# A change to a kernel

A Trainium2 kernel in Tile. Each change is traced through the code before it is run; then its result is given, and at the end why.

## The inputs

From the reference program:

~~~python
kernel_name = 'mk_decoder_preln_d4_seqx_r8_7e2dc1'
~~~

The reference program's inputs, by name, type and shape:

~~~text
x: float32 [4, 256, 128]
ctx_1024: float32 [4, 256, 128]
itok_BxS_0_511: int32 [4, 256]
L0_attn_W_Q: float32 [8, 128, 16]
L0_attn_W_K: float32 [8, 128, 16]
L0_attn_W_V: float32 [8, 128, 16]
L0_attn_W_G: float32 [128, 128]
L0_attn_W_O: float32 [128, 128]
L0_attn_gn_weight: float32 [128]
L0_attn_gn_bias: float32 [128]
L0_xattn_w_q: float32 [128, 128]
L0_xattn_w_kv: float32 [128, 16]
L0_xattn_w_concat: float32 [128, 128]
L0_ffn_router_w: float32 [16, 128]
L0_ffn_gate_up_proj: float32 [16, 128, 256]
L0_ffn_down_proj: float32 [16, 128, 128]
L0_ffn_shared_gate_w: float32 [512, 128]
L0_ffn_shared_up_w: float32 [512, 128]
L0_ffn_shared_down_w: float32 [128, 512]
L1_attn_q: float32 [128]
L1_attn_k: float32 [128]
L1_attn_log_decay: float32 [16]
L1_attn_norm_weight: float32 [128]
L1_attn_o_w: float32 [128, 128]
L1_xattn_w_kv_comp: float32 [128, 32]
L1_xattn_w_q_down: float32 [128, 48]
L1_xattn_w_q_up: float32 [48, 1024]
L1_xattn_w_q_rope: float32 [48, 1024]
L1_xattn_w_k_up: float32 [32, 1024]
L1_xattn_w_k_rope: float32 [32, 64]
L1_xattn_w_v_up: float32 [32, 1024]
L1_xattn_w_out: float32 [1024, 128]
L1_ffn_router_indices: int32 [256, 2]
L1_ffn_routing_weights: float32 [256, 8]
L1_ffn_gate_up_proj: float32 [8, 128, 256]
L1_ffn_gate_up_proj_bias: float32 [8, 256]
L1_ffn_down_proj: float32 [8, 128, 128]
L1_ffn_down_proj_bias: float32 [8, 128]
L2_attn_Wq: float32 [128, 128]
L2_attn_bq: float32 [128]
L2_attn_Wk: float32 [128, 128]
L2_attn_bk: float32 [128]
L2_attn_Wv: float32 [128, 128]
L2_attn_bv: float32 [128]
L2_attn_Wo: float32 [128, 128]
L2_attn_bo: float32 [128]
L2_xattn_Wq: float32 [128, 128]
L2_xattn_bq: float32 [128]
L2_xattn_Wk: float32 [128, 128]
L2_xattn_bk: float32 [128]
L2_xattn_Wv: float32 [128, 128]
L2_xattn_bv: float32 [128]
L2_xattn_Wo: float32 [128, 128]
L2_xattn_bo: float32 [128]
L2_ffn_ln1_w: float32 [128]
L2_ffn_ln1_b: float32 [128]
L2_ffn_w1: float32 [512, 128]
L2_ffn_b1: float32 [512]
L2_ffn_ln2_w: float32 [512]
L2_ffn_ln2_b: float32 [512]
L2_ffn_w2: float32 [128, 512]
L2_ffn_b2: float32 [128]
L3_attn_Wq: float32 [128, 1024]
L3_attn_bq: float32 [1024]
L3_attn_Wk: float32 [128, 1024]
L3_attn_bk: float32 [1024]
L3_attn_Wv: float32 [128, 1024]
L3_attn_bv: float32 [1024]
L3_attn_Wo: float32 [1024, 128]
L3_attn_bo: float32 [128]
L3_xattn_Wq: float32 [128, 128]
L3_xattn_bq: float32 [128]
L3_xattn_Wk: float32 [128, 128]
L3_xattn_bk: float32 [128]
L3_xattn_Wv: float32 [128, 128]
L3_xattn_bv: float32 [128]
L3_xattn_ln_g: float32 [128]
L3_xattn_ln_b: float32 [128]
L3_xattn_Wo: float32 [128, 128]
L3_xattn_bo: float32 [128]
L3_ffn_shared_up: float32 [512, 128]
L3_ffn_shared_gate: float32 [512, 128]
L3_ffn_shared_down: float32 [128, 512]
L3_ffn_routed_up: float32 [7, 512, 128]
L3_ffn_routed_gate: float32 [7, 512, 128]
L3_ffn_routed_down: float32 [7, 128, 512]
L3_ffn_router_w: float32 [7, 128]
~~~

## The kernel

This version passes the check below. Parts that the changes do not touch are left out, as marked.

~~~python
import math
from contextlib import ExitStack
import numpy as np
import concourse.bass as bass
import concourse.tile as tile
from concourse import mybir
from concourse._compat import with_exitstack
from concourse.masks import make_causal_mask, make_identity
F32 = mybir.dt.float32
F32R = mybir.dt.float32r
BF16 = mybir.dt.bfloat16
I32 = mybir.dt.int32
U32 = mybir.dt.uint32
AF = mybir.ActivationFunctionType
ALU = mybir.AluOpType
AX = mybir.AxisListType
P = 128
# ... lines 18 to 25 stand in the diff
    def add(self, name, a):
        a = np.asarray(a, np.float32)
        n = int(np.prod(a.shape[1:]))
        self.at[name] = (self.cols, a.shape)
        self.parts.append((self.cols, n, a))
        self.cols += n
    def array(self):
        out = np.zeros((P, self.cols), np.float32)
        for c, n, a in self.parts:
            out[: a.shape[0], c : c + n] = a.reshape(a.shape[0], n)
        return out
    def view(self, t, name):
        c, shape = self.at[name]
        v = t[: shape[0], c : c + int(np.prod(shape[1:]))]
        if len(shape) == 3:
            v = v.rearrange("p (a b) -> p a b", a=shape[1])
        elif len(shape) == 4:
            v = v.rearrange("p (a b c) -> p a b c", a=shape[1], b=shape[2])
        return v
def slots(w, heads, slot):
    w = np.asarray(w)
    w = w.reshape(w.shape[0], heads, -1)
    out = np.zeros((w.shape[0], heads, slot), w.dtype)
    out[:, :, : w.shape[2]] = w
    return out.reshape(w.shape[0], heads * slot)
def fourfold(w, heads):
    w = np.asarray(w)
    w = w.reshape(w.shape[0], heads, 1, 8)
    return np.broadcast_to(w, (w.shape[0], heads, 4, 8)).reshape(w.shape[0], heads * 32)
LOW_Q = np.tile(np.repeat([0.0, 1.0, 0.0, 1.0], 8), 4).reshape(P, 1).astype(np.float32)
LOW_K = np.tile(np.repeat([0.0, 0.0, 1.0, 1.0], 8), 4).reshape(P, 1).astype(np.float32)
def by_group(w):
    return np.ascontiguousarray(w.reshape(-1, P, w.shape[1]).transpose(1, 0, 2))
# ... lines 59 to 62 left out
def swap_pairs(w):
    return w.reshape(*w.shape[:-1], -1, 2)[..., ::-1].reshape(w.shape)
def xpos_tables():
    dh, half = 16, 8
    pos = np.arange(S, dtype=np.float64)
# ... lines 68 to 72 left out
    for sc in (scale, 1.0 / scale):
# ... lines 74 to 76 left out
        out.append(t.reshape(P, 2, S).astype(np.float32))
# ... lines 78 to 100 left out
def pack(a):
    s = {}
    q = s["L0A"] = Slab()
    for n in "QK":
        w = a[f"L0_attn_W_{n}"].transpose(1, 0, 2)
        q.add(n, slots(w, 8, 32).reshape(P, 2, P))
        q.add(n + "s", slots(swap_pairs(w), 8, 32).reshape(P, 2, P))
# ... lines 108 to 114 stand in the diff
    q.add("tQ", tq)
    q.add("tK", tk)
    decay = decay_table()
# ... lines 118 to 120 left out
    q = s["L0X"] = Slab()
# ... lines 122 to 126 left out
    q = s["C8"] = Slab()
# ... lines 128 to 137 left out
    al = np.zeros((4, 32, 4, S))
    slope = alibi_slopes().reshape(4, 4) * math.sqrt(8.0)
    for g in range(4):
        al[:, 2 * g : 2 * g + 2, g] = 1.0
        al[:, 8:10, g] = -slope[g][:, None, None] * np.arange(S)
    q = s["C8a"] = Slab()
    q.add("al", al.reshape(P, 4, S))
    m = s["M"] = Slab()
    m.add("iota", rows(np.arange(16)))
    m.add("r0", a["L0_ffn_router_w"].T)
    m.add("r3", a["L3_ffn_router_w"].T)
# ... lines 149 to 154 stand in the diff
        q.add("g", gu[4 * i : 4 * i + 4, :, :P].transpose(1, 0, 2))
        q.add("u", gu[4 * i : 4 * i + 4, :, P:].transpose(1, 0, 2))
        q.add("d", dn[4 * i : 4 * i + 4].transpose(1, 0, 2))
    def shared(name, g, u, d):
# ... lines 159 to 162 left out
    shared("L0F4", a["L0_ffn_shared_gate_w"], a["L0_ffn_shared_up_w"], a["L0_ffn_shared_down_w"])
    q = s["L1A"] = Slab()
# ... lines 165 to 170 left out
    q = s["L1K"] = Slab()
# ... lines 172 to 176 left out
    q = s["L1X"] = Slab()
# ... lines 178 to 183 left out
    q = s["L1Xa"] = Slab()
    q.add("qu", paired(a["L1_xattn_w_q_up"], 48))
    q.add("ku", paired(a["L1_xattn_w_k_up"], 32))
    q = s["L1Xb"] = Slab()
# ... lines 188 to 200 left out
    for n in ("attn", "xattn"):
        q = s["L2A" if n == "attn" else "L2X"] = Slab()
# ... lines 203 to 211 left out
    q = s["L2F"] = Slab()
    for n in ("b1", "ln2_w", "ln2_b"):
        q.add(n, rows(a["L2_ffn_" + n]))
    q = s["L2Fw"] = Slab()
# ... lines 216 to 219 left out
    for x in "qkv":
        q = s["L3A" + x] = Slab()
        q.add(x, a[f"L3_attn_W{x}"].reshape(P, 8, P))
    q = s["L3Ao"] = Slab()
    q.add("o", by_group(a["L3_attn_Wo"]))
    q = s["L3X"] = Slab()
    for x in "qkvo":
# ... lines 227 to 230 left out
    shared("L3F7", a["L3_ffn_shared_gate"], a["L3_ffn_shared_up"], a["L3_ffn_shared_down"])
    for e in range(7):
        shared(f"L3F{e}", a["L3_ffn_routed_gate"][e], a["L3_ffn_routed_up"][e], a["L3_ffn_routed_down"][e])
# ... lines 234 to 242 left out
def interleaved(*threads):
    live = [[0.0, i, g] for i, g in enumerate(threads)]
    while live:
# ... lines 246 to 251 left out
def tile_decoder(ctx: ExitStack, tc: tile.TileContext, slabs, dram, out):
    nc = tc.nc
    const = ctx.enter_context(tc.tile_pool(name="const", bufs=1))
    wts = ctx.enter_context(tc.tile_pool(name="wts", bufs=SLOTS))
    work = ctx.enter_context(tc.tile_pool(name="work", bufs=1))
    small = ctx.enter_context(tc.tile_pool(name="small", bufs=2))
    psum = ctx.enter_context(tc.tile_pool(name="psum", bufs=2, space=bass.MemoryType.PSUM))
# ... lines 259 to 265 left out
    class Weights:
        def __init__(self, name, tile, cuts=()):
            self.slab, self.t = slabs[name], tile
            n = self.slab.cols
            for c0, c1 in zip((0, *cuts), (*cuts, n)):
                nc.sync.dma_start(self.t[:, c0:c1], dram[name][:, c0:c1])
        def __getitem__(self, name):
            return self.slab.view(self.t, name)
# ... lines 274 to 297 stand in the diff
        t = const.tile([P, 4, P], F32, tag=f"x{hf}", name=f"x{hf}")
# ... lines 299 to 315 stand in the diff
    make_identity(nc, ident)
    ident16 = const.tile([P, P], BF16, tag="ident16", name="ident16")
    nc.vector.tensor_copy(ident16, ident)
    tri = const.tile([P, P], F32, tag="tri", name="tri")
    make_causal_mask(nc, tri, NEG)
    ones = const.tile([P, P], F32, tag="ones", name="ones")
    nc.gpsimd.memset(ones, 1.0)
    mhalf = const.tile([P, 1], F32, tag="mhalf", name="mhalf")
# ... lines 324 to 333 stand in the diff
            return work.tile(list(shape), dtype, tag=f"{tag}{hf}", bufs=2, name=f"{name}_{hf}")
        def gt(name, shape, dtype=F32):
            return work.tile(list(shape), dtype, tag=f"gt{hf}", bufs=2, name=f"{name}_{hf}")
        def one(tag, name, shape=(P, 4, P), bufs=1):
            return work.tile(list(shape), F32, tag=f"{tag}{hf}", bufs=bufs, name=f"{name}_{hf}")
        def sm(name, shape, dtype=F32):
            tag = f"sm{'x'.join(map(str, shape[1:]))}{dtype}_{hf}"
            return small.tile(list(shape), dtype, tag=tag, name=f"{name}_{hf}")
        def ps(name, shape=(P, 512), dtype=F32):
            return psum.tile(list(shape), dtype, tag="ps", name=f"{name}_{hf}")
        def sc_tile(name):
            return psum.tile([P, 2, 512], F32, tag="sc", name=f"{name}_{hf}")
        def av_tile(name, shape=(P, 512)):
            return psum.tile(list(shape), F32, tag=f"av{hf}", bufs=1, name=f"{name}_{hf}")
        def rsqrt(var, eps, scale=1.0):
            o = sm("ri", list(var.shape))
            nc.vector.tensor_scalar(o, var, scale, eps, ALU.mult, ALU.add)
            nc.gpsimd.tensor_tensor(o, o, mhalf.to_broadcast(list(var.shape)), ALU.pow)
# ... lines 352 to 369 left out
        def normalised(tiles=4):
# ... lines 371 to 373 left out
            yT = one("yT", "yT", (P, 512), 2)
            evac(yT[:, : tiles * P], pt)
            return yT
        def add_bias(bo):
            nc.gpsimd.tensor_tensor(x, x, bo.unsqueeze(1).to_broadcast([P, 4, P]), ALU.add)
        def add_batch(b, po):
            c = slice(2 * (b % 2), 2 * (b % 2) + 2)
            nc.vector.tensor_tensor(x[:, c, :], po, x[:, c, :], ALU.add)
        def batch(yT, b):
            return yT[:, (b % 2) * S : (b % 2 + 1) * S]
# ... lines 384 to 391 left out
        def retention():
            w, tb, dec = ring["L0A"], ring["L0T"], [ring["L0D0"], ring["L0D1"]]
            yT = normalised()
# ... lines 395 to 405 left out
            def project(b):
                qk = {}
                for n in "QK":
                    r = big("qt" if n == "Q" else "kt", f"r{n}{b}", [P, 2, S])
                    for g in range(2):
                        pq = ps(f"p{n}{b}_{g}", (P, 2, S))
                        nc.tensor.matmul(pq[:, 0, :], w[n][:, g, :], batch(yT, b), start=True, stop=True)
                        nc.tensor.matmul(pq[:, 1, :], w[n + "s"][:, g, :], batch(yT, b), start=True, stop=True)
                        m = t2(f"m{n}{b}_{g}", (P, 2, S))
# ... lines 415 to 418 left out
                for c in range(2):
                    nc.tensor.matmul(pv[:, c, :], batch(yT, b)[:, c * P : (c + 1) * P], w["V"], start=True, stop=True)
                v = big("v", f"rv{b}", [P, 2, P])
                evac(v, pv)
                return qk["Q"], qk["K"], v
            def scores(b, hp, f):
                q, k, _ = f
                sc = sc_tile(f"rs{b}_{hp}")
# ... lines 427 to 435 left out
                s = t4(f"rp{b}_{hp}", [P, 2, 3 * P])
# ... lines 437 to 441 left out
            def product(b, hp, f, s):
                v = f[2]
                if hp == 0:
                    ys[b] = av_tile(f"ry{b}", (P, 2, P))
                y = ys[b]
                for i in range(2):
                    h = slice((2 * hp + i) * 16, (2 * hp + i + 1) * 16)
                    nc.tensor.matmul(y[:, 0, h], s[:, i, 0:P], v[:, 0, h], start=True, stop=True)
                    nc.tensor.matmul(y[:, 1, h], s[:, i, P : 2 * P], v[:, 0, h], start=True, stop=False)
                    nc.tensor.matmul(y[:, 1, h], s[:, i, 2 * P : 3 * P], v[:, 1, h], start=False, stop=True)
                if hp == 3:
                    finish(b, y)
            def finish(b, y):
# ... lines 455 to 458 left out
                yc = t2(f"yc{b}", (P, 16, 16))
                nc.vector.tensor_tensor(yc, y3, mean.unsqueeze(2).to_broadcast([P, 16, 16]), ALU.subtract)
                sq = t2(f"sq{b}", (P, 16, 16))
# ... lines 462 to 465 left out
                yn = t2(f"yn{b}", (P, 2, P))
# ... lines 467 to 473 left out
                o = t2(f"ro{b}", (P, S))
                nc.vector.tensor_scalar(o, pt, gwb[:, 0:1], gwb[:, 1:2], ALU.mult, ALU.add)
# ... lines 476 to 482 stand in the diff
            yield 5
            waiting = None
            for b in batches:
                for hp in range(4):
                    s = scores(b, hp, f)
                    if waiting is not None:
                        product(*waiting)
                    waiting = (b, hp, f, s)
# ... lines 491 to 502 stand in the diff
            for n in ("lq", "lk", "lo", "sel", "one"):
                c8[n] = const.tile(
                    list(w[n].shape), F32R if n in ("sel", "one") else F32, tag=f"c8{n}", name=f"c8{n}"
                )
                nc.vector.tensor_copy(c8[n], w[n])
            ring.done("C8")
            c8["nm"] = []
            for i in range(2):
                m = const.tile([P, 2, P], F32R, tag=f"c8nm{i}", name=f"c8nm{i}")
                z = t2(f"c8z{i}", (P, 2, 4, 32))
# ... lines 513 to 515 left out
                c8["nm"].append(m)
        def halves(out, v, low, bias, low_bias):
            h = t2("half", v.shape, F32R)
            if bias is None:
                nc.scalar.activation(h, v, AF.Identity, scale=low)
                nc.vector.tensor_tensor(out, v, h.bitcast(F32), ALU.subtract)
            else:
                nc.scalar.activation(h, v, AF.Identity, scale=low, bias=low_bias)
                nc.vector.scalar_tensor_tensor(out, v, bias, h.bitcast(F32), ALU.add, ALU.subtract)
        def alibi8():
            w = ring["C8a"]
            al = shared["c8"]["al"] = const.tile([P, 4, S], F32R, tag="luT", name="al")
            for g in range(0, 4, 2):
                halves(al[:, g : g + 2, :], w["al"][:, g : g + 2, :], shared["c8"]["lo"], None, None)
            ring.done("C8a")
        def values8(name, heads):
            v = big("v", name, [P, 2, heads, 32])
            nc.gpsimd.memset(v, 0.0)
            nc.gpsimd.memset(v[:, :, :, 8:9], 1.0)
            return v
        def attention8(stage, pre, values, wo, causal=False):
            c8 = shared["c8"]
            f, vs, nmT, mx, ots, avs = {}, {}, {}, {}, {}, {}
            def first(b, u):
                q, k = f[b]
                g, r0 = u // 2, u % 2 * 2
                sc = sc_tile(f"{stage}sa{b}_{u}")
                if u == 0:
                    mx[b] = sm("mx8", [P, 2, 4, 4])
                for qc in range(2):
                    nk = (qc + 1) * P if causal else S
                    for i in range(2):
                        r = slice(32 * (r0 + i), 32 * (r0 + i) + 32)
                        o = sc[:, i, qc * S : qc * S + nk]
                        nc.tensor.matmul(
                            o, q(g)[r, qc * P : (qc + 1) * P], k(g)[r, :nk], start=True, stop=not causal
                        )
                        if causal:
                            nc.tensor.matmul(o, c8["one"][r, :], c8["al"][r, g, :nk], start=False, stop=True)
                if causal:
# ... lines 556 to 569 left out
                if u == 7:
                    m = c8["nm"][hf]
# ... lines 572 to 580 left out
                    pt = ps(f"{stage}nt{b}", (P, S))
                    for c in range(2):
                        nc.tensor.transpose(pt[:, c * P : (c + 1) * P], m[:, c, :].bitcast(F32), ident)
                    t = gt(f"{stage}nm{b}", [P, S], F32R)
                    nc.scalar.copy(t, pt)
                    nmT[b] = t
            def second(b, u):
                q, k = f[b]
                g, r0 = u // 2, u % 2 * 2
                sc = sc_tile(f"{stage}sb{b}_{u}")
                p = t4(f"{stage}p{b}_{u}", [P, 2, 2, S])
                for i in range(2):
                    r = slice(32 * (r0 + i), 32 * (r0 + i) + 32)
                    if causal:
                        for kc in range(2):
                            q0 = kc * P
                            o = sc[:, i, kc * S + q0 : kc * S + S]
                            nc.tensor.matmul(
                                o, c8["al"][r, g, kc * P : (kc + 1) * P], nmT[b][r, q0:], start=True, stop=False
# ... lines 600 to 632 left out
            def product(b, u, p):
                v = vs[b]
                g, r0 = u // 2, u % 2 * 2
                if u % 4 == 0:
                    avs[b] = av_tile(f"{stage}av{b}_{g}", (P, 2, S))
                if u == 0:
                    ots[b] = big("ot", f"{stage}o{b}", [P, 4, S])
                av = avs[b]
                for kc in range(2):
                    q0 = kc * P if causal else 0
                    for i in range(2):
                        r = 32 * (r0 + i)
                        nc.tensor.matmul(
                            av[r : r + 32, g % 2, q0:],
                            v(2 * u + i, kc),
                            p[:, i, kc, q0:],
                            start=(kc == 0),
                            stop=(kc == 1),
                        )
                if u % 4 == 3:
                    evac(ots[b][:, g - 1 : g + 1, :], av)
            def finish(b):
                ot = ots.pop(b)
                on = t2(f"{stage}on{b}", (P, 2, P))
                for c in range(2):
                    pt = ps(f"{stage}ot{b}_{c}", (P, 4, P))
                    for g in range(4):
                        nc.tensor.transpose(pt[:, g, :], ot[:, g, c * P : (c + 1) * P], ident)
# ... lines 661 to 669 left out
                pt = transposed(on, 2, f"{stage}oT{b}")
                o = t2(f"{stage}of{b}", (P, S))
                evac(o, pt)
                po = ps(f"{stage}po{b}", (P, 2, P))
                for c in range(2):
                    nc.tensor.matmul(po[:, c, :], o[:, c * P : (c + 1) * P], wo, start=True, stop=True)
                add_batch(b, po)
            f[batches[0]] = pre(batches[0])
# ... lines 678 to 680 left out
            for s in range(n + lead + 1):
                if s < n:
                    b, u = batches[s // 8], s % 8
                    first(b, u)
                    if s == 3:
                        yield 0.7
                        f[batches[1]] = pre(batches[1])
                        yield 2
                j = s - lead
                if 0 <= j < n:
                    b = batches[j // 8]
                    if j % 8 == 0:
                        vs[b] = values(b)
                    waiting.append((b, j % 8, second(b, j % 8)))
                if j >= 1:
                    done = waiting.pop(0)
                    product(*done)
                    if done[1] == 7:
                        yield 1
                        finish(done[0])
                yield 0.7 * (s < n) + 1.2 * (j >= 0)
        def cross0():
            w, c8 = ring["L0X"], shared["c8"]
            yT = normalised()
            yield 4
            def pre(b):
                qt = big("qt", f"xq{b}", [P, 4, S], F32R)
                per_group(
                    w["q"], batch(yT, b), 4, lambda g, pq: halves(qt[:, g : g + 2, :], pq, c8["lq"], None, None)
# ... lines 710 to 712 left out
                kt = big("kt", f"xk{b}", [P, S], F32R)
                halves(kt, pk, c8["lk"], None, None)
                return lambda g: qt[:, g, :], lambda g: kt
            def values(b):
                pv = ps(f"xpv{b}", (P, 2, 8))
                for c in range(2):
                    nc.tensor.matmul(pv[:, c, :], context(b)[:, c * P : (c + 1) * P], w["v"], start=True, stop=True)
                v = values8(f"xv{b}", 1)
                nc.vector.tensor_copy(v[:, :, 0, 0:8], pv)
                return lambda h, kc: v[:, kc, 0, :]
            yield from attention8("x0", pre, values, w["o"])
            ring.done("L0X")
        def heads16(stage, slab, causal, cross):
            w, c8 = ring[slab], shared["c8"]
            if causal and "al" not in c8:
                alibi8()
            yT = normalised()
            add_bias(w["bo"])
            yield 4
            def source(b):
                return context(b) if cross else batch(yT, b)
            def pre(b):
                qt = big("qt", f"{stage}q{b}", [P, 4, S], F32R)
                kt = big("kt", f"{stage}k{b}", [P, 4, S], F32R)
                def use(t, n):
                    def to(g, pq):
                        for j in range(2):
                            i = slice(g + j, g + j + 1)
                            halves(t[:, g + j, :], pq[:, j, :], c8["l" + n], w["b" + n][:, i], w["l" + n][:, i])
                    return to
                per_group(w["q"], batch(yT, b), 4, use(qt, "q"))
                per_group(w["k"], source(b), 4, use(kt, "k"))
                return lambda g: qt[:, g, :], lambda g: kt[:, g, :]
            def values(b):
                pv = ps(f"{stage}pv{b}", (P, 2, P))
                for c in range(2):
                    nc.tensor.matmul(pv[:, c, :], source(b)[:, c * P : (c + 1) * P], w["v"], start=True, stop=True)
                v = values8(f"{stage}v{b}", 16)
                for c in range(2):
                    nc.vector.tensor_tensor(
                        v[:, c, :, 0:8],
                        pv[:, c, :].rearrange("p (h d) -> p h d", d=8),
                        w["bv"].rearrange("p (h d) -> p h d", d=8),
                        ALU.add,
                    )
# ... lines 758 to 774 stand in the diff
            pt = transposed(o.rearrange("p (t q) -> p t q", q=P), 4, "fT")
            nc.vector.tensor_tensor(x, pt.rearrange("p (t q) -> p t q", q=P), x, ALU.add)
# ... lines 777 to 783 stand in the diff
            pt = ps("cT")
            for t in range(4):
                nc.tensor.transpose(pt[:n, t * P : (t + 1) * P], cw[:, t, :], ident)
            cT = one("y", "cT", (P, 512))
            evac(cT[:n, :], pt[:n, :])
            return cT
        def experts0():
            yT = normalised()
            yield 4
            pl = ps("lg", (P, 4, 16))
            for t in range(4):
                nc.tensor.matmul(pl[:, t, :], yT[:, t * P : (t + 1) * P], wM["r0"], start=True, stop=True)
# ... lines 796 to 808 left out
            for t in range(4):
                nc.vector.tensor_scalar(
                    cw[:, t, :], wM["iota"], ixf[:, t : t + 1], sg[:, t : t + 1], ALU.is_equal, ALU.mult
# ... lines 812 to 836 stand in the diff
            e = sm("le", [P, 1])
            nc.vector.tensor_scalar(e, w["ld"], -1.0, 80.0, ALU.mult, ALU.min)
            nc.scalar.activation(e, e, AF.Exp)
# ... lines 840 to 845 left out
            nc.tensor.matmul(pq, w["same"], qk, start=True, stop=True)
            nc.vector.tensor_copy(cols[:, 0:1], pq)
            nc.vector.tensor_tensor(cols[:, 1:2], pq, w["nw"], ALU.mult)
            shared["lin"] = lam, cols
        def linear():
            w = ring["L1A"]
            if "lin" not in shared:
                linear_prepare(w)
            lam, cols = shared["lin"]
            yT = normalised()
            yield 4
            s = t2("ls", (P, 2, S))
            for b in range(2):
                nc.vector.tensor_tensor_scan(s[:, b, :], lam, yT[:, b * S : (b + 1) * S], 0.0, ALU.mult, ALU.add)
            s = s.rearrange("p b t -> p (b t)")
            sq = t2("lsq")
            nc.scalar.activation(sq, s, AF.Square, scale=cols[:, 0:1])
            o = t2("lo")
# ... lines 864 to 866 left out
            po = ps("lr", (P, 4, P))
# ... lines 868 to 870 left out
            for t in range(4):
                c = slice(t * P, (t + 1) * P)
                nc.tensor.matmul(po[:, t, :], o[:, c], w["o"], start=True, stop=True)
            rs = rsqrt(pm, 1e-6, 1.0 / D)
            for t in range(4):
                nc.vector.scalar_tensor_tensor(x[:, t, :], po[:, t, :], rs[:, t : t + 1], x[:, t, :], ALU.mult, ALU.add)
            ring.done("L1A")
            yield 4
        def latent_keys():
            w = ring["L1K"]
# ... lines 881 to 888 left out
            none = const.tile([P, 2, 8], F32, tag="lnone", name="lnone")
# ... lines 890 to 893 left out
            mask = const.tile([P, 8, 3], F32, tag="lmask", name="lmask")
            nc.vector.tensor_scalar(mask, ok, -NEG, NEG, ALU.mult, ALU.add)
            nc.vector.tensor_scalar(s, s, 0.0, 257.0, ALU.max, ALU.min)
            at = sm("lat", [P, 2, 8])
            for b in range(B):
                nc.vector.tensor_scalar(at[:, 0, 2 * b : 2 * b + 2], s[:, 2 * b : 2 * b + 2], 258.0 * b, None, ALU.add)
            nc.vector.tensor_tensor(at[:, 1], s, w["t"], ALU.subtract)
            ati = const.tile([P, 2, 8], I32, tag="lati", name="lati")
            nc.vector.tensor_copy(ati, at)
            uT = const.tile([P, 24, P], F32, tag="luT", name="luT")
            kv = const.tile([P, 8, 3, 32], F32, tag="lkv", name="lkv")
            def fetch(i):
                got = []
# ... lines 907 to 916 left out
            got = [fetch(0), fetch(1)]
# ... lines 918 to 926 left out
            for b in range(B):
                mb = t2(f"lmb{b}", (P, P))
                nc.vector.tensor_copy(mb, mean[:, b : b + 1].to_broadcast([P, P]))
                nc.tensor.matmul(pm[:, b, :], mb, w["kvc"], start=True, stop=True)
            mkv = const.tile([P, B, 32], F32, tag="lmkv", name="lmkv")
            evac(mkv, pm)
            yield 4
            for i in range(8):
                rows3, turns = got.pop(0)
                pt = transposed(rows3.rearrange("p (j f) -> p j f", j=3), 3, f"lrT{i}")
                rT = t2(f"lrTs{i}", (P, 3, P))
# ... lines 938 to 941 left out
                u = t2(f"lu{i}", (P, 3, P))
                cos, sin = (turns[:, 192 * k : 192 * k + 192].rearrange("p (j f) -> p j f", j=3) for k in range(2))
                m = t2(f"lm{i}", (P, 2, 3, 64))
# ... lines 945 to 953 left out
                if i + 2 < 8:
                    got.append(fetch(i + 2))
                yield 2
                pu = ps(f"luT{i}", (P, 3 * P))
# ... lines 958 to 961 left out
            shared["keys"] = mask, uT, kv
            ring.done("L1K")
        def latent_prepare(w, wa, wb):
# ... lines 965 to 974 left out
            wo = const.tile([P, 4, P], F32, tag="mwo", name="mwo")
            for g in range(4):
                for pr in range(2):
                    po = ps(f"mo{g}_{pr}", (P, P))
                    for j in (pr, pr + 2):
                        h = 4 * g + j
                        r = slice(64 * (h % 2), 64 * (h % 2) + 64)
                        nc.tensor.matmul(
                            po[32 * j : 32 * j + 32, :], wb["vu"][r, h // 2, :], wb["o"][r, h // 2, :], start=True, stop=True
                        )
                    for j in (pr, pr + 2):
                        evac(wo[32 * j : 32 * j + 32, g, :], po[32 * j : 32 * j + 32, :])
                yield 2
# ... lines 988 to 994 stand in the diff
            mask, uT, kv = shared["keys"]
            scale = 1.0 / math.sqrt(128.0)
            g = w["g"].rearrange("p (a b) c -> p a (b c)", a=2)
            yT = normalised()
            yield 4
            pq = ps("lq", (P, 4, 48))
            for t in range(4):
                nc.tensor.matmul(pq[:, t, :], yT[:, t * P : (t + 1) * P], w["qd"], start=True, stop=True)
# ... lines 1003 to 1006 left out
            for t in range(4):
                i = 4 * hf + t
                for j in range(3):
                    pc = sc_tile(f"lc{i}_{j}")
                    for a in range(2):
                        nc.tensor.matmul(pc[:, a, 0:384], uT[:96, 3 * i + j, :], g[:96, a, :], start=True, stop=True)
                    m = t4(f"lpr{i}_{j}", [P, 2, 8, 48])
# ... lines 1014 to 1016 left out
                        qd[:, t, :].unsqueeze(1).unsqueeze(1).to_broadcast([P, 2, 8, 48]),
                        ALU.mult,
# ... lines 1019 to 1025 stand in the diff
            s4 = sco.rearrange("p t j h -> p t h j")
            mx, rec = sm("lmx", [P, 64]), sm("lrc", [P, 64])
            def over(v):
# ... lines 1029 to 1034 left out
            nc.vector.tensor_tensor(s4, s4, over(rec).unsqueeze(3).to_broadcast([P, 4, 16, 3]), ALU.mult)
            yield 3
            for t in range(4):
# ... lines 1038 to 1044 stand in the diff
                        sco[:, t, j, :].unsqueeze(2).to_broadcast([P, 16, 32]),
                        kv[:, i, j, :].unsqueeze(1).to_broadcast([P, 16, 32]),
                        ALU.mult,
                    )
                    zs.append(z)
# ... lines 1050 to 1052 left out
                zT = t2(f"lzs{i}", (P, 4, P))
                nc.scalar.copy(zT.rearrange("p g t -> p (g t)"), pt)
                po = ps(f"lpo{i}", (P, P))
                for gg in range(4):
                    nc.tensor.matmul(po, zT[:, gg, :], wo[:, gg, :], start=(gg == 0), stop=(gg == 3))
                nc.vector.tensor_tensor(x[:, t, :], po, x[:, t, :], ALU.add)
                yield 3
        def experts1():
            w = wM
            yT = normalised(2)
# ... lines 1063 to 1076 left out
            cT = one("y", "c8Ts", (P, S))
            evac(cT[:8, :], pt[:8, :])
            pb = ps("p8b", (P, 2, P))
            for t in range(2):
                nc.tensor.matmul(pb[:, t, :], cT[:8, t * P : (t + 1) * P], w["bd"], start=True, stop=True)
# ... lines 1082 to 1084 left out
            for e in range(8):
                wp, i = ring[f"L1F{e // 4}"], e % 4
                gu = sc_tile("gu1")
                nc.tensor.matmul(gu[:, 0, :S], wp["g"][:, i, :], yT[:, :S], start=True, stop=True)
                nc.tensor.matmul(gu[:, 1, :S], wp["u"][:, i, :], yT[:, :S], start=True, stop=True)
                g = t2("g1", (P, S))
                nc.vector.tensor_scalar(g, gu[:, 0, :S], w["bg"][:, e : e + 1], 7.0, ALU.add, ALU.min)
                sg = t2("sg1", (P, S))
                nc.scalar.activation(sg, g, AF.Tanh, scale=0.5 * 1.702)
                u = t2("u1", (P, S))
# ... lines 1095 to 1097 left out
                h = t2("h1", (P, S))
# ... lines 1099 to 1101 left out
                for t in range(2):
                    nc.tensor.matmul(pd[:, t, :], h[:, t * P : (t + 1) * P], wp["d"][:, i, :], start=True, stop=True)
# ... lines 1104 to 1108 left out
            ring.done("L1F0", "L1F1")
# ... lines 1110 to 1143 left out
        def ternary():
# ... lines 1145 to 1165 left out
            for t in range(4):
                if t % 2 == 0:
                    hs.append(big("kt", f"bh{t}", [P, 2, 512]))
                    gs.append(t4(f"bg{t}", [P, 2, 512]))
# ... lines 1170 to 1175 left out
            for t in range(4):
                z2 = t2(f"bn{t}", (P, 1, 512))
# ... lines 1178 to 1185 left out
                q2T = t2(f"bq2{t}", (P, 512), BF16)
                nc.scalar.copy(q2T, pt2)
                po = ps(f"bo{t}", (P, P))
                for c in range(4):
                    nc.tensor.matmul(
                        po,
# ... lines 1192 to 1196 left out
                nc.vector.scalar_tensor_tensor(x[:, t, :], po, dq2, x[:, t, :], ALU.mult, ALU.add)
                yield 4
            ring.done("L2Fw", "L2F")
        def heads64():
            wq, wk, wv, wo = (ring["L3A" + n][n] for n in "qkvo")
            yT = normalised()
            add_bias(wM["bo3"])
            yield 4
            for b in batches:
                src = batch(yT, b)
                qt, kt = ([big(n, f"h{n}{b}_{i}", [P, 4, S]) for i in range(2)] for n in ("qt", "kt"))
                ot = [big("ot", f"ho{b}_{i}", [P, 4, S]) for i in range(2)]
                v = [big("v", f"hv{b}_{c}", [P, 1024]) for c in range(2)]
                def use_q(g, pq):
                    for j in range(2):
                        nc.vector.tensor_scalar(
                            qt[g // 4][:, g % 4 + j, :], pq[:, j, :], wM["b3q"][:, g + j : g + j + 1], 0.125, ALU.add, ALU.mult
                        )
                def use_k(g, pk):
                    for j in range(2):
                        nc.scalar.activation(
                            kt[g // 4][:, g % 4 + j, :], pk[:, j, :], AF.Identity, bias=wM["b3k"][:, g + j : g + j + 1]
# ... lines 1219 to 1224 left out
                for c in range(2):
                    for n in range(2):
                        pv = ps(f"hpv{b}_{c}{n}")
                        nc.tensor.matmul(
                            pv, src[:, c * P : (c + 1) * P], wvf[:, 512 * n : 512 * n + 512], start=True, stop=True
# ... lines 1230 to 1235 stand in the diff
                        for i in range(2):
                            r = slice(64 * i, 64 * i + 64)
                            nc.tensor.matmul(
                                sc[:, i, qc * S : (qc + 1) * S],
                                qt[hp // 4][r, hp % 4, qc * P : (qc + 1) * P],
                                kt[hp // 4][r, hp % 4, :],
# ... lines 1242 to 1248 left out
                    p = t4(f"h6p{b}_{hp}", [P, 2, 2, S])
# ... lines 1250 to 1267 left out
                def product(hp, p):
                    av = av_tile(f"h6av{b}_{hp}", (P, S))
                    pts = []
                    for i in range(2):
                        pt = ps(f"h6pt{b}_{hp}_{i}")
                        for kc in range(2):
                            for qc in range(2):
                                nc.tensor.transpose(
                                    pt[:, kc * S + qc * P : kc * S + qc * P + P], p[:, i, qc, kc * P : (kc + 1) * P], ident
                                )
                        t = t2(f"h6pT{b}_{hp}_{i}")
                        evac(t, pt)
                        pts.append(t)
                    for kc in range(2):
                        for i in range(2):
                            nc.tensor.matmul(
                                av[64 * i : 64 * i + 64, :],
                                v[kc][:, 128 * hp + 64 * i : 128 * hp + 64 * i + 64],
                                pts[i][:, kc * S : (kc + 1) * S],
                                start=(kc == 0),
                                stop=(kc == 1),
                            )
                    nc.vector.tensor_scalar(ot[hp // 4][:, hp % 4, :], av, wM["b3v"][:, hp : hp + 1], None, ALU.add)
                waiting = None
                for hp in range(8):
                    p = scores(hp)
                    yield 2
                    if waiting is not None:
                        product(*waiting)
                    waiting = (hp, p)
                    yield 3.3
                product(*waiting)
                yield 3.3
                po = ps(f"hpo{b}", (P, 2, P))
                for c in range(2):
                    for g in range(8):
                        nc.tensor.matmul(
                            po[:, c, :], ot[g // 4][:, g % 4, c * P : (c + 1) * P], wo[:, g, :], start=(g == 0), stop=(g == 7)
# ... lines 1306 to 1312 stand in the diff
            add_bias(w["bo"])
            yield 4
            prj = {}
            for n in "qkv":
                pp = ps(f"a{n}", (P, 4, P))
                for t in range(4):
                    src = yT if n == "q" else ctxT[:, 512 * hf : 512 * hf + 512]
                    nc.tensor.matmul(pp[:, t, :], src[:, t * P : (t + 1) * P], w[n], start=True, stop=True)
                r = one("yT", "ask", (P, 4, P), 2) if n == "k" else big("v" if n == "q" else "ot", f"as{n}", [P, 4, P])
# ... lines 1322 to 1325 left out
            for t in range(4):
                q = prj["q"][:, t, :].rearrange("p (h d) -> p h d", d=8)
                k = prj["k"][:, t, :].rearrange("p (h d) -> p h d", d=8)
                for i in range(2):
                    m = big("qt", f"am{t}{i}", [P, 8, 16, 8])
# ... lines 1331 to 1349 left out
            for t in range(4):
                v = prj["v"][:, t, :].rearrange("p (g d) -> p d g", d=8)
                for i in range(2):
                    m = big("kt", f"aw{t}{i}", [P, 8, 8, 16])
# ... lines 1354 to 1363 left out
            z = t2("az", (P, 4, P))
# ... lines 1365 to 1367 left out
            zT = t2("azs")
            nc.vector.tensor_scalar(zT, pt, w["lg"], w["lb"], ALU.mult, ALU.add)
            po = ps("apo", (P, 4, P))
            for t in range(4):
                nc.tensor.matmul(po[:, t, :], zT[:, t * P : (t + 1) * P], w["o"], start=True, stop=True)
            nc.vector.tensor_tensor(x, po, x, ALU.add)
            ring.done("L3X")
            yield 3
        def experts3():
            yT = normalised()
            yield 4
            pl = ps("lg3", (P, 4, 7))
            for t in range(4):
                nc.tensor.matmul(pl[:, t, :], yT[:, t * P : (t + 1) * P], wM["r3"], start=True, stop=True)
# ... lines 1382 to 1409 left out
            for t in range(4):
                for j, c in ((0, cw), (1, c1)):
                    nc.vector.tensor_scalar(
                        c[:, t, :], wM["iota"][:, 0:8], ixf[:, t, j : j + 1], tv[:, t, j : j + 1], ALU.is_equal, ALU.mult
                    )
# ... lines 1415 to 1454 stand in the diff
            yield from heads64()
            yield from across_heads()
            yield from experts3()
        return run()
    interleaved(half(0), half(1))
def kernel(**inputs):
    import concourse.bacc as _bacc
    import concourse.tile as _tile
    from concourse.bass_utils import run_bass_kernel_spmd as _run
    slabs, plain = pack({k: np.asarray(v) for k, v in inputs.items()})
    nc = _bacc.Bacc("TRN2", target_bir_lowering=False, num_devices=1)
    arrays, dram = {}, {}
    for name, a in [*plain.items(), *((n, s.array()) for n, s in slabs.items())]:
        a = np.ascontiguousarray(a)
        arrays[f"in_{name}_dram"] = a
        dram[name] = nc.dram_tensor(f"in_{name}_dram", a.shape, mybir.dt.from_np(a.dtype), kind="ExternalInput").ap()
    out = nc.dram_tensor("out_0_dram", (B, S, D), F32, kind="ExternalOutput").ap()
    with _tile.TileContext(nc) as tc:
        tile_decoder(tc, slabs, dram, out)
    r = _run(nc, [arrays], core_ids=[0])
    return r.results[0]["out_0_dram"]
~~~

## The check

Each version is built for the chip and then run in the instruction-level simulator with its race detector on. The run must end, and the outputs must be finite and agree with the reference within bounds. A version can fail by a data race, a semaphore race, a deadlock, NaN or inf, wrong values, a read of memory that it has not written, or a refusal by the build. The simulator fills memory that was never written with NaN and refuses most reads of bytes that still belong to an earlier tile. Tile gives a tile its slot at its first write; tiles of one tag take their slots in the order in which the code first writes them, while other ready work may be reordered; a deadlock over slots is found when the kernel is built.

## Change 1, to the kernel above

~~~diff
--- before.py
+++ after.py
@@ -18,8 +18,8 @@
 B, S, D = 4, 256, 128
 NEG = -1.0e30
 MAGIC = 12582912.0
-SLOT, SLOTS = 1552, 8
-HOLD = 55.0
+SLOT, SLOTS = 1552, 4
+HOLD = 80.0
 class Slab:
     def __init__(self):
         self.cols, self.at, self.parts = 0, {}, []
@@ -108,7 +108,6 @@
     tq, tk = xpos_tables()
     q.add("V", a["L0_attn_W_V"].transpose(1, 0, 2).reshape(P, P))
     q.add("G", a["L0_attn_W_G"])
-    q.add("O", a["L0_attn_W_O"])
     q.add("gw", column(a["L0_attn_gn_weight"]))
     q.add("gb", column(a["L0_attn_gn_bias"]))
     q = s["L0T"] = Slab()
@@ -149,6 +148,7 @@
     for x in "qkv":
         m.add("b3" + x, column(a[f"L3_attn_b{x}"]))
     m.add("bo3", rows(a["L3_attn_bo"]))
+    m.add("O", a["L0_attn_W_O"])
     gu, dn = a["L0_ffn_gate_up_proj"], a["L0_ffn_down_proj"]
     for i in range(4):
         q = s[f"L0F{i}"] = Slab()
@@ -274,24 +274,25 @@
     def kept(name):
         return Weights(name, const.tile([P, slabs[name].cols], F32, tag=f"w_{name}", name=f"w_{name}"))
     class Ring:
-        def __init__(self, order):
-            self.order, self.got, self.left, self.n = order, {}, [u for _, u in order], 0
-            self.at = {name: i for i, (name, _) in enumerate(order)}
+        def __init__(self, hf, order):
+            self.hf, self.order, self.got, self.n = hf, order, {}, 0
+            self.at = {name: i for i, name in enumerate(order)}
+            self.free = [False] * len(order)
             self.pump()
         def pump(self):
-            while self.n < len(self.order) and (self.n < SLOTS or self.left[self.n - SLOTS] == 0):
-                name = self.order[self.n][0]
-                slab = name.split("#")[0]
-                cuts = (slabs[slab].at["V"][0],) if slab == "L0A" else ()
-                self.got[name] = Weights(slab, wts.tile([P, SLOT], F32, tag="wts", name=f"w_{name.replace('#', '_')}"), cuts)
+            while self.n < len(self.order) and (self.n < SLOTS or self.free[self.n - SLOTS]):
+                name = self.order[self.n]
+                cuts = (slabs[name].at["V"][0],) if name == "L0A" else ()
+                t = wts.tile([P, SLOT], F32, tag=f"wts{self.hf}", name=f"w_{name}_{self.hf}")
+                self.got[name] = Weights(name, t, cuts)
                 self.n += 1
         def __getitem__(self, name):
             assert name in self.got, name
             return self.got[name]
         def done(self, *names):
             for name in names:
-                self.left[self.at[name]] -= 1
-                assert self.left[self.at[name]] >= 0, name
+                assert not self.free[self.at[name]], name
+                self.free[self.at[name]] = True
             self.pump()
     xs = []
     for hf in range(2):
@@ -299,17 +300,14 @@
         nc.sync.dma_start(t, dram["x"][2 * hf : 2 * hf + 2].rearrange("b (c p) d -> p (b c) d", p=P))
         xs.append(t)
     segi = const.tile([P, 8], I32, tag="segi", name="segi")
-    ring = Ring(
-        [("L0A", 2), ("L0T", 2), ("L0D0", 2), ("L0D1", 2)]
-        + [("L1K", 1), ("C8", 1), ("L0X", 2)]
-        + [(f"L0F{i}#{hf}", 1) for hf in range(2) for i in (4, 0, 1, 2, 3)]
-        + [("L1A", 2), ("L1X", 2), ("L1Xa", 1), ("L1Xb", 1), ("L1F0", 1), ("L1F1", 1)]
-        + [("C8a", 1), ("L2A", 2), ("L2X", 2), ("L2Fw", 2), ("L2F", 2)]
-        + [("L3Aq", 2), ("L3Ak", 2), ("L3Av", 2), ("L3Ao", 2), ("L3X", 2)]
-        + [(f"L3F{e}#{hf}", 1) for hf in range(2) for e in (7, 0, 1, 2, 3, 4, 5, 6)]
-    )
+    first_half = ["L0A", "L0T", "L0D0", "L0D1", "C8", "L0X"]
+    first_half += [f"L0F{i}" for i in (4, 0, 1, 2, 3)]
+    first_half += ["L1A", "L1Xa", "L1Xb", "L1F0", "L1F1", "C8a", "L2A", "L2X", "L2Fw", "L2F"]
+    first_half += ["L3Aq", "L3Ak", "L3Av", "L3Ao", "L3X"] + [f"L3F{e}" for e in (7, 0, 1, 2, 3, 4, 5, 6)]
+    alone = ("C8", "L1Xa", "L1Xb", "L1F0", "L1F1", "C8a")
+    rings = [Ring(0, first_half), Ring(1, ["L1K"] + [n for n in first_half if n not in alone])]
     nc.sync.dma_start(segi, dram["seg"])
-    wM = kept("M")
+    wM, wX = kept("M"), kept("L1X")
     ctxT = const.tile([P, B * S], F32, tag="ctxT", name="ctxT")
     nc.sync.dma_start(ctxT, dram["ctxT"])
     ident = const.tile([P, P], F32, tag="ident", name="ident")
@@ -324,10 +322,10 @@
     nc.gpsimd.memset(mhalf, -0.5)
     shared = {}
     def half(hf):
-        x = xs[hf]
+        x, ring = xs[hf], rings[hf]
         batches = (2 * hf, 2 * hf + 1)
         def t2(name, shape=(P, 512), dtype=F32):
-            return work.tile(list(shape), dtype, tag=f"t2_{hf}", bufs=5, name=f"{name}_{hf}")
+            return work.tile(list(shape), dtype, tag=f"t2_{hf}", bufs=4, name=f"{name}_{hf}")
         def t4(name, shape):
             return work.tile(list(shape), F32, tag=f"t4_{hf}", bufs=2, name=f"{name}_{hf}")
         def big(tag, name, shape, dtype=F32):
@@ -476,7 +474,7 @@
                 nc.gpsimd.tensor_tensor(o, o, gts[b], ALU.mult)
                 po = ps(f"rpo{b}", (P, 2, P))
                 for c in range(2):
-                    nc.tensor.matmul(po[:, c, :], o[:, c * P : (c + 1) * P], w["O"], start=True, stop=True)
+                    nc.tensor.matmul(po[:, c, :], o[:, c * P : (c + 1) * P], wM["O"], start=True, stop=True)
                 add_batch(b, po)
             f = project(batches[0])
             gate(batches[0])
@@ -491,12 +489,13 @@
                     if hp == 2 and b == batches[0]:
                         f_next = project(b + 1)
                         gate(b + 1)
+                        ring.done("L0A", "L0T")
                         yield 5
                     yield 3
                 f = f_next
             product(*waiting)
             yield 3
-            ring.done("L0A", "L0T", "L0D0", "L0D1")
+            ring.done("L0D0", "L0D1")
         def prepare8():
             w = ring["C8"]
             c8 = shared["c8"] = {}
@@ -758,17 +757,35 @@
                 return lambda h, kc: v[:, kc, h, :]
             yield from attention8(stage, pre, values, w["o"], causal)
             ring.done(slab)
-        def gate_up(wg, wu, src_g, src_u):
+        def gate_up(n, wg, wu, src_g, src_u):
             gu = sc_tile("gu")
             nc.tensor.matmul(gu[:, 0, :], wg, src_g, start=True, stop=True)
             nc.tensor.matmul(gu[:, 1, :], wu, src_u, start=True, stop=True)
-            h = t2("h")
+            h = big(("qt", "kt")[n % 2], "h", [P, 512])
             nc.scalar.copy(h, gu[:, 0, :])
             sl = t2("sl")
             nc.scalar.activation(sl, gu[:, 0, :], AF.Tanh, scale=0.5)
             nc.vector.tensor_tensor(h, h, gu[:, 1, :], ALU.mult)
             nc.vector.scalar_tensor_tensor(h, sl, 1.0, h, ALU.add, ALU.mult)
             return h
+        def through(slab, acc, jobs, cost):
+            down = []
+            def product(last):
+                q, k, wd, h, first = down.pop(0)
+                nc.tensor.matmul(acc, wd, h, start=first, stop=last)
+                if k == 3:
+                    ring.done(f"{slab}{q}")
+            for n, (p, i, source) in enumerate(jobs):
+                wp = ring[f"{slab}{p}"]
+                h = gate_up(n, wp["g"][:, i, :], wp["u"][:, i, :], *source())
+                down.append((p, i, wp["d"][:, i, :], h, n == 0))
+                if len(down) > 2:
+                    product(False)
+                yield cost
+            product(False)
+            product(True)
+            add_half(acc)
+            yield 2
         def add_half(acc):
             o = t2("fo")
             nc.scalar.mul(o, acc, 0.5)
@@ -777,7 +794,7 @@
         def weighted(cT, e, n, yT):
             bc = ps("bc")
             nc.tensor.matmul(bc, ident[:n, e : e + 1].to_broadcast([n, P]), cT[:n, :], start=True, stop=True)
-            xe = t2("xe")
+            xe = big("ot", "xe", [P, 512])
             nc.vector.tensor_tensor(xe, bc, yT, ALU.mult)
             return xe
         def combine_T(cw, n):
@@ -812,25 +829,10 @@
                 )
             cT = combine_T(cw, 16)
             yield 4
-            acc = av_tile("acc0")
-            jobs = [(4, i, None) for i in range(4)] + [(p, i, 4 * p + i) for p in range(4) for i in range(4)]
-            down = []
-            for n, (p, i, e) in enumerate(jobs):
-                wp = ring[f"L0F{p}#{hf}"]
-                xe = yT if e is None else weighted(cT, e, 16, yT)
-                h = gate_up(wp["g"][:, i, :], wp["u"][:, i, :], xe, xe)
-                down.append((p, i, wp["d"][:, i, :], h))
-                if n:
-                    q, k, *d = down.pop(0)
-                    nc.tensor.matmul(acc, *d, start=(n == 1), stop=False)
-                    if k == 3:
-                        ring.done(f"L0F{q}#{hf}")
-                yield 3.4
-            q, k, *d = down.pop(0)
-            nc.tensor.matmul(acc, *d, start=False, stop=True)
-            ring.done(f"L0F{q}#{hf}")
-            add_half(acc)
-            yield 2
+            jobs = [(4, i, lambda: (yT, yT)) for i in range(4)]
+            for e in range(16):
+                jobs.append((e // 4, e % 4, lambda e=e: (weighted(cT, e, 16, yT),) * 2))
+            yield from through("L0F", av_tile("acc0"), jobs, 3.4)
         def linear_prepare(w):
             lam = const.tile([P, S], F32, tag="lam", name="lam")
             cols = const.tile([P, 2], F32, tag="lcols", name="lcols")
@@ -988,7 +990,7 @@
             ring.done("L1Xa", "L1Xb")
             shared["mwo"] = wo
         def latent():
-            w = ring["L1X"]
+            w = wX
             if "mwo" not in shared:
                 yield from latent_prepare(w, ring["L1Xa"], ring["L1Xb"])
             wo = shared["mwo"]
@@ -1019,7 +1021,6 @@
                     )
                     nc.vector.tensor_reduce(sco[:, t, j, :], m.rearrange("p a h d -> p (a h) d"), AX.X, ALU.add)
                     yield 2.2
-            ring.done("L1X")
             s3 = sco.rearrange("p t j h -> p (t j) h")
             mk = mask[:, 4 * hf : 4 * hf + 4, :].rearrange("p t j -> p (t j)")
             nc.vector.tensor_tensor(s3, s3, mk.unsqueeze(2).to_broadcast([P, 12, 16]), ALU.add)
@@ -1038,7 +1039,7 @@
                 i = 4 * hf + t
                 zs = []
                 for j in range(3):
-                    z = t2(f"lz{i}_{j}", (P, 16, 32))
+                    z = big(("qt", "kt", "v")[j], f"lz{i}_{j}", [P, 16, 32])
                     eng = nc.gpsimd if j == 0 else nc.vector
                     eng.tensor_tensor(
                         z,
@@ -1230,6 +1231,8 @@
                         )
                         evac(v[c][:, 512 * n : 512 * n + 512], pv)
                 yield 4
+                if b == batches[1]:
+                    ring.done("L3Aq", "L3Ak", "L3Av")
                 def scores(hp):
                     sc = sc_tile(f"h6sc{b}_{hp}")
                     for qc in range(2):
@@ -1306,7 +1309,7 @@
                         )
                 add_batch(b, po)
                 yield 3.5
-            ring.done(*("L3A" + n for n in "qkvo"))
+            ring.done("L3Ao")
         def across_heads():
             w = ring["L3X"]
             yT = normalised()
@@ -1415,40 +1418,27 @@
             nc.vector.tensor_tensor(cw, cw, c1, ALU.add)
             cT = combine_T(cw, 8)
             yield 6
-            acc = av_tile("acc3")
-            down = []
-            for e in (7, 0, 1, 2, 3, 4, 5, 6):
-                wp = ring[f"L3F{e}#{hf}"]
-                xe = yT if e == 7 else weighted(cT, e, 8, yT)
-                for i in range(4):
-                    h = gate_up(wp["g"][:, i, :], wp["u"][:, i, :], yT, xe)
-                    down.append((e, i, wp["d"][:, i, :], h))
-                    if len(down) > 1:
-                        q, k, *d = down.pop(0)
-                        nc.tensor.matmul(acc, *d, start=(q == 7 and k == 0), stop=False)
-                        if k == 3:
-                            ring.done(f"L3F{q}#{hf}")
-                    yield 2.7
-            q, k, *d = down.pop(0)
-            nc.tensor.matmul(acc, *d, start=False, stop=True)
-            ring.done(f"L3F{q}#{hf}")
-            add_half(acc)
-            yield 2
+            xe = {7: yT}
+            def source(e, i):
+                if i == 0 and e != 7:
+                    xe[e] = weighted(cT, e, 8, yT)
+                return yT, xe[e]
+            jobs = [(e, i, lambda e=e, i=i: source(e, i)) for e in (7, 0, 1, 2, 3, 4, 5, 6) for i in range(4)]
+            yield from through("L3F", av_tile("acc3"), jobs, 2.7)
             nc.sync.dma_start(out[2 * hf : 2 * hf + 2].rearrange("b (c p) d -> p (b c) d", p=P), x)
         def run():
+            if hf == 1:
+                yield from latent_keys()
+                yield HOLD
+            yield from retention()
             if hf == 0:
                 prepare8()
-            else:
-                yield from latent_keys()
-            yield from retention()
             yield from cross0()
             yield from experts0()
             yield from linear()
             yield from latent()
             if hf == 0:
                 yield from experts1()
-            else:
-                yield HOLD
             yield from heads16("a2", "L2A", True, False)
             yield from heads16("x2", "L2X", False, True)
             yield from ternary()
~~~

### Trace

1. The hunks in order.
- `SLOTS` goes 8 to 4, `HOLD` 55 to 80.
- `"O"` moves from slab L0A to slab M.
- `Ring` becomes one per half, with tags `wts0` and `wts1`.
- L1X becomes the const tile `wX`. Tag `t2_` goes from 5 to 4 buffers.
- Retention reads `wM["O"]` and frees L0A and L0T early.
- `gate_up` puts `h` in `qt`/`kt`; `through` delays the down product by two; `xe` moves to `ot`, and `z` in `latent` to `qt`/`kt`/`v`.
- heads64 frees q, k, v early.
- `run` moves `prepare8` after retention, and half 1's `HOLD` to before its retention.

2. Does the ring always hold a slab when it is read? Ring 0 starts with L0A, L0T, L0D0, L0D1. After `project(b + 1)`, `ring.done("L0A", "L0T")` opens indices 4 and 5, C8 and L0X, and `prepare8` then reads C8. In the middle, C8a is index 16 and needs L1Xa (12), freed by `latent_prepare`. L2A (17) needs L1Xb (13). At the end, L3X follows L3Aq by four, and L3Aq is freed in the second batch. Ring 1 starts L1K, L0A, L0T, L0D0; `ring.done("L1K")` opens L0D1 before retention. The assertions hold for a half that does its own work.

3. `through`, by hand with 20 jobs. Jobs 0 and 1 only append. At n=2 the first product runs with `start=True`, since its stored flag is `n == 0`. At n=19 job 17 is multiplied. Then `product(False)` takes job 18 and `product(True)` job 19. The slab is marked done after its k=3 matmul in code order. One accumulation group with a single start is what the Trainium skill asks of a group in a PSUM bank. `h` of jobs n and n-2 share a tag with two slots, and job n-4 has been consumed by then. This closes.

4. Space. The weight slots stay at 2·4·1552·4 bytes. `t2` gives back 2·2048 bytes; M gains 512 bytes, and L1X gains at most 6208. The growth is at most 2624 bytes; the total cannot be formed.

5. Operands. `wM["O"]` is [128, 128] F32 in SBUF, written by the `kept("M")` DMA, so it is a legal moving operand. `z` in `big` on gpsimd is in SBUF. Nothing new touches PSUM from GpSimd.

6. State passed between halves. `shared["c8"]` is written by half 0 after about 37 units of printed yields (5, eight times 3, 5, 3). Half 1 reads it in `cross0`, beyond `latent_keys`, `HOLD` 80 and retention, so it exists. `shared["keys"]` is written early by half 1.

7. A shared slot remains. `uT = const.tile([P, 24, P], F32, tag="luT", ...)` and, in `alibi8`, `const.tile([P, 4, S], F32, tag="luT", name="al")` use one tag in pool `const` with `bufs=1`. So `al` gets its slot only after every reader of `uT`. The readers are both halves' `latent` matmuls, `uT[:96, 3 * i + j, :]`. Is half 1's `latent` still issued before half 0 calls `alibi8`?

8. Before the change: half 1 ran `latent_keys` (printed yields 4 + 8·2 = 20), then the same stages as half 0, and held only after `latent`. The common stages by printed yields are retention 37, cross0 about 40, experts0 4+4+68+2 = 78, linear 8, and `latent` up to the last `uT` read about 4 + 12·2.2 = 30. Half 1's last read is near 20+193 = 213. Half 0 reaches `alibi8` near 37+40+78+8+45+8 = 216 plus E, the cost of `experts1`. The order was right.

9. After the change: half 1's last `uT` read is near 20+80+193 = 293. Half 0 still reaches `alibi8` at about 216 + E. The order survives only if E is about 77 or more. The yields of `experts1` are left out, as is the body of `interleaved`, taken here to advance the thread with the least accumulated cost. `experts1` has eight experts on 256 columns; experts0 charges 3.4 per expert on 512 columns. At that price E is some 30 to 40. Hidden yields in `latent_keys` would only widen the gap.

10. What follows when `alibi8` comes first. The first write of `al` waits for half 1's `latent` matmuls. Half 0 goes on in `first(b, 0)`: the q·k matmul, the first write of the `sc_tile` tile, takes a slot of tag `sc`, and the next matmul, `c8["al"][r, g, :nk]`, cannot run. That `sc` slot is not released. Tag `sc` has two slots and is shared by both halves, since `sc_tile` carries no `hf` in its tag. Units u=0 and u=1 hold both slots. Half 1's remaining `sc_tile("gu")` and `sc_tile(f"lc{i}_{j}")` tiles are written later in code order, so they queue behind. Those `lc` matmuls are the readers whose end `al` needs. The cycle is `al` → release of `uT` → half 1's `lc` tiles → `sc` slots → half 0's `sa` tiles → `al`. Reordering of ready work does not break it, because tiles of one tag are first written in code order.

11. Remaining places. With four `t2` buffers, printed users hold few at a time (`yc`, `sq`, `yn`, `o`; `g`, `sg`, `u`, `h`); the left-out lines of `latent_keys` cannot be judged. `xe` in experts3 lives for four jobs in `ot` with two slots. L1Xa and L1Xb are read only by half 0, which reaches `latent` about 92 units before half 1.

12. Weighing. Ring, accumulation and operand placement hold. The moved `HOLD` puts half 1's reads of `uT` after half 0's request for the same one-buffer slot, unless `experts1` is far more costly than it looks. The forecast is a slot deadlock, found when the kernel is built. The uncertainty is the unseen `experts1` cost.

Verdict before the run: it deadlocks (chance of passing: 27 in 100).

### Result

The version deadlocked.

~~~text
DeadlockException: Deadlock detected!
Tile x2v0_0_4174 (needed by I-4175, InstMemset from kernel.py::532) is waiting for a slot of tag 'v0' of pool 'work' (bufs=2); all of that tag's slots are held by a2v0_0_3396, a2v1_0_3680.
Tile al_3060 (needed by I-3063, InstTensorTensor from kernel.py::520) is waiting for a slot of tag 'luT' of pool 'const' (bufs=1); all of that tag's slots are held by luT_168.
Tile w_L2F_0_3067 (needed by I-3068, InstDMACopy from kernel.py::271) is waiting for a slot of tag 'wts0' of pool 'wts' (bufs=4); all of that tag's slots are held by w_C8a_0_2215, w_L2A_0_2217, w_L2Fw_0_3058, w_L2X_0_3056.
Tile a2sa0_2_0_3198 (needed by I-3199, InstMatmult from kernel.py::549) is waiting for a slot of tag 'sc' of pool 'psum' (bufs=2); all of that tag's slots are held by a2sa0_0_0_3161, a2sa0_1_0_3186.
Tile w_L2F_1_3379 (needed by I-3380, InstDMACopy from kernel.py::271) is waiting for a slot of tag 'wts1' of pool 'wts' (bufs=4); all of that tag's slots are held by w_L1A_1_2794, w_L2A_1_2919, w_L2Fw_1_3176, w_L2X_1_3049.
If the tiles on a line above must be live at the same time, raise bufs= for their tag or give some of them another tag.
  line 1462, in kernel: with _tile.TileContext(nc) as tc:
~~~

## Trying a fix

Steps 7 to 10 found it: `al_3060` waits for tag `luT`, held by `luT_168`, while `a2sa0_0_0_3161` and `a2sa0_1_0_3186` hold `sc`. The moved `HOLD` set it off. A repair must order half 1's last `uT` read before `alibi8`; ordering costs no SBUF, unlike a separate tag.

~~~diff
--- before.py
+++ after.py
@@ -725,4 +725,6 @@
             w, c8 = ring[slab], shared["c8"]
             if causal and "al" not in c8:
+                while "read1" not in shared:
+                    yield 1
                 alibi8()
             yT = normalised()
@@ -1022,4 +1024,5 @@
                     nc.vector.tensor_reduce(sco[:, t, j, :], m.rearrange("p a h d -> p (a h) d"), AX.X, ALU.add)
                     yield 2.2
+            shared[f"read{hf}"] = True
             s3 = sco.rearrange("p t j h -> p (t j) h")
             mk = mask[:, 4 * hf : 4 * hf + 4, :].rearrange("p t j -> p (t j)")
~~~

Half 0 now yields until half 1 has issued its `uT` matmuls, so `al` waits only for earlier code. Half 1 still has yields of 3 and four times 3 before `heads16`, so half 0 should write `al` first and `ring["C8a"]` stays half 0's. No tile is added. The risks are the unseen `interleaved` and a later fault, perhaps in `ternary` with four `t2` buffers, that the deadlock hid. Chance of passing: 77 in 100.

The patched version passed the check.

The run confirms that issuing half 1's `uT` matmuls before `alibi8` removes the deadlock; it was not run on a chip. The patch cures the fault for the check and keeps the rings and `HOLD` where the change put them. It shortens half 0's lead in code order at its causal `heads16`; it does not end it, since half 0 must still be the one to call `alibi8`. The order was not the only possible repair, as "must" said above: a separate tag for `al` would also remove the `luT` wait, at a cost in SBUF that was not tried. Its dependence on the left-out `interleaved` was named as a risk; the two hunks were tested only together.

## Why change 1 failed

`al` and `uT` share a tag in a pool with `bufs=1`, so the first write of `al` waits for the last read of `uT`. Where that read comes later in code order, it can queue behind half 0's tiles that wait for `al`. In the printed lines of the first kernel nothing states this order: it followed from the costs of the yields, with `yield HOLD` placed after half 1's `latent`.

On a chip. The build stops while the instructions are being ordered, so no program exists and nothing reaches a chip.

The trace in hindsight. Step 7 decided it, with steps 9 and 10; the result confirms the `luT` wait and the two `a2sa` tiles holding `sc`. One figure is off: step 11's 92 is the lead left after the printed 8 of `latent_prepare`; by the trace's own prices half 0 reaches `latent` 100 units (20 + 80) before half 1, which changes nothing in the forecast. Step 7 also misquotes the tile `al` as `F32`; the code has `F32R`, and the wait over the tag is the same. The priced schedule of steps 8 and 9 rested on guesses: the yields of `experts1`, the hidden ones of `latent_keys` and the body of `interleaved` are left out. The result settles that `alibi8` came before half 1's last `uT` read, and the patched version passes once that order is reversed. The message names no `lc` tile, but `w_L2F_1_3379` is loaded by half 1's `ring.done("L1A")`, which comes before its `latent`. By the numbers in the names the `lc` tiles therefore stand behind `a2sa0_2_0_3198` in tag `sc`, as step 10 has it. `w_L1A_1_2794` is still held, so half 1 had not even finished `linear`; the message does not show what held it there.

To carry over. When a change moves a hold or reorders two interleaved threads, list each tag whose slots both threads use, and check that no last reader of a tile that holds a slot depends, directly or through the slots of another tag, on work that waits for that slot.
